# Start-up of the first query group: split input load, bias signs on VectorE, and sign transposes spread over two PSUM banks

A Trainium2 kernel in raw Bass, reviewed for correctness before it was run.

## The reference

~~~python
import numpy as np
import jax
import jax.numpy as jnp
def _softmax(x, axis=-1):
    return jax.nn.softmax(x, axis=axis)
def _gelu(x):
    return jax.nn.gelu(x, approximate=True)
def _silu(x):
    return jax.nn.silu(x)
def _sigmoid(x):
    return jax.nn.sigmoid(x)
def _layernorm(x, axis=-1, eps=1e-05):
    m = jnp.mean(x, axis=axis, keepdims=True)
    v = jnp.var(x, axis=axis, keepdims=True)
    return (x - m) / jnp.sqrt(v + eps)
def _scatter_add(tgt, idx, src, axis=0):
    return tgt.at[idx].add(src)
def _segment_sum(src, seg, n):
    return jax.ops.segment_sum(src, seg, n)
kernel_name = 'mk_seq_postln_d1_jaxref_r4_702da6'
def setup_inputs(seed: int=0):
    np.random.seed(seed)
    _w = jnp.asarray
    def _L0_attn_setup():
        import jax, jax.numpy as jnp
        import numpy as np
        B, T, D = (4, 512, 256)
        def ste_sign(x):
            return jax.lax.stop_gradient(jnp.sign(x) - x) + x
        key = jax.random.key(seed)
        kx, kq, kk, kv = jax.random.split(key, 4)
        return {'x': jax.random.normal(kx, (B, T, D), dtype=jnp.float32), 'bv_q': jax.random.normal(kq, (D,), dtype=jnp.float32) * 0.02, 'bv_k': jax.random.normal(kk, (D,), dtype=jnp.float32) * 0.02, 'bv_v': jax.random.normal(kv, (D,), dtype=jnp.float32) * 0.02}
    _L0_attn_in = _L0_attn_setup()
    def _L0_ffn_setup():
        import math
        import jax, jax.numpy as jnp
        import numpy as np
        CAPACITY_FACTOR = 1.25
        key = jax.random.key(seed)
        ks = jax.random.split(key, 5)
        B, S, H, F, E = (4, 1024, 256, 256, 32)
        scale_in = 1.0 / math.sqrt(H)
        scale_mid = 1.0 / math.sqrt(F)
        return {'x': jax.random.normal(ks[0], (B, S, H), dtype=jnp.float32), 'w_router': jax.random.normal(ks[1], (H, E), dtype=jnp.float32) * scale_in, 'w_gate': jax.random.normal(ks[2], (E, H, F), dtype=jnp.float32) * scale_in, 'w_up': jax.random.normal(ks[3], (E, H, F), dtype=jnp.float32) * scale_in, 'w_down': jax.random.normal(ks[4], (E, F, H), dtype=jnp.float32) * scale_mid}
    _L0_ffn_in = _L0_ffn_setup()
    _d = {'L0_attn_x': _L0_attn_in['x'], 'L0_attn_bv_q': _L0_attn_in['bv_q'], 'L0_attn_bv_k': _L0_attn_in['bv_k'], 'L0_attn_bv_v': _L0_attn_in['bv_v'], 'L0_ffn_w_router': _L0_ffn_in['w_router'], 'L0_ffn_w_gate': _L0_ffn_in['w_gate'], 'L0_ffn_w_up': _L0_ffn_in['w_up'], 'L0_ffn_w_down': _L0_ffn_in['w_down']}
    _x0 = _d['L0_attn_x']
    _d['L0_attn_x'] = jax.random.normal(jax.random.fold_in(jax.random.key(seed), 1), (4, 2048, 256), dtype=_x0.dtype)
    del _x0
    return _d
def reference(L0_attn_x, L0_attn_bv_q, L0_attn_bv_k, L0_attn_bv_v, L0_ffn_w_router, L0_ffn_w_gate, L0_ffn_w_up, L0_ffn_w_down):
    def _L0_attn_ref(x, bv_q, bv_k, bv_v):
        import jax, jax.numpy as jnp
        import numpy as np
        B, T, D = (4, 512, 256)
        def ste_sign(x):
            return jax.lax.stop_gradient(jnp.sign(x) - x) + x
        d = x.shape[-1]
        scale = d ** (-0.5)
        bq = ste_sign(bv_q)
        bk = ste_sign(bv_k)
        bv = ste_sign(bv_v)
        Q = ste_sign(x * bq)
        K = ste_sign(x * bk)
        V = x * bv
        scores = jnp.einsum('btd,bsd->bts', Q, K) * scale
        t = x.shape[1]
        causal = jnp.tril(jnp.ones((t, t), dtype=bool))
        scores = jnp.where(causal, scores, -jnp.inf)
        attn = jax.nn.sigmoid(scores * 4.0)
        attn = jnp.where(causal, attn, 0.0)
        return jnp.einsum('bts,bsd->btd', attn, V)
    def _L0_ffn_ref(x, w_router, w_gate, w_up, w_down):
        import math
        import jax, jax.numpy as jnp
        import numpy as np
        CAPACITY_FACTOR = 1.25
        B, S, H = x.shape
        E = w_gate.shape[0]
        T = B * S
        C = int(math.ceil(CAPACITY_FACTOR * T / E))
        xt = x.reshape(T, H)
        logits = xt @ w_router
        probs = jax.nn.softmax(logits, axis=-1)
        top1 = jnp.argmax(probs, axis=-1)
        gate = jnp.take_along_axis(probs, top1[:, None], axis=1)[:, 0]
        onehot = jax.nn.one_hot(top1, E, dtype=jnp.int32)
        pos = jnp.cumsum(onehot, axis=0)[jnp.arange(T), top1] - 1
        accepted = pos < C
        slot = jnp.where(accepted, top1 * C + pos, E * C)
        buf = jnp.zeros((E * C + 1, H), dtype=x.dtype).at[slot].set(xt)
        buf = buf[:E * C].reshape(E, C, H)
        g = jnp.einsum('ech,ehf->ecf', buf, w_gate)
        u = jnp.einsum('ech,ehf->ecf', buf, w_up)
        y = jnp.einsum('ecf,efh->ech', jax.nn.silu(g) * u, w_down)
        out_tok = y.reshape(E * C, H)[jnp.clip(slot, 0, E * C - 1)]
        out_tok = jnp.where(accepted[:, None], out_tok * gate[:, None], 0.0)
        return (xt + out_tok).reshape(B, S, H)
    x = L0_attn_x
    x = _layernorm(x + _L0_attn_ref(x, L0_attn_bv_q, L0_attn_bv_k, L0_attn_bv_v), axis=-1)
    x = _layernorm(x + _L0_ffn_ref(x, L0_ffn_w_router, L0_ffn_w_gate, L0_ffn_w_up, L0_ffn_w_down), axis=-1)
    return x
_drawn_inputs = setup_inputs
def setup_inputs(seed=0):
    import zlib
    import numpy as np
    out = dict(_drawn_inputs(seed))
    spreads = {}
    factors = {}
    for name, (base, spread) in spreads.items():
        noise = np.random.default_rng([zlib.crc32(name.encode()), seed]).standard_normal(out[name].shape)
        drawn = base * np.exp(spread * noise) if base else spread * noise
        out[name] = jnp.asarray(drawn.astype(out[name].dtype))
    for name, factor in factors.items():
        out[name] = (out[name] * factor).astype(out[name].dtype)
    return out
~~~

## The kernel before

This version passed the check below.

Parts that the change does not touch are left out, as marked.

~~~python
from contextlib import ExitStack
import numpy as np
import concourse.bass as bass
from concourse import mybir
ALU = mybir.AluOpType
ACT = mybir.ActivationFunctionType
AX_X = mybir.AxisListType.X
F32 = mybir.dt.float32
F32R = mybir.dt.float32r
BF16 = mybir.dt.bfloat16
U32 = mybir.dt.uint32
P = 128
EPS = 1e-5
MASKED = -30000.0
SKIP = 65536.0
NOBODY = 1 << 20
GT = 4
GQ = GT * P
WRING = 5
SB = 4
PV = SB
SUM = {0: (4, 4), 1: (13, 13), 2: (23, 24), 3: (40, 40)}
STATS = {3: 1, 0: 6, 1: 17, 2: 25}
NORM = {3: (6, 6, 7, 7), 0: (10, 11, 11, 11), 1: (21, 22, 23, 23), 2: (30, 31, 31, 32)}
TURN = {3: 5, 0: 11, 1: 20, 2: 29}
COPY = {3: 9, 0: 14, 1: 23, 2: 33}
ROUTE = {3: 6, 0: 12, 1: 24, 2: 30}
LCOPY = {3: 9, 0: 16, 1: 28, 2: 34}
LTURN = {3: 6, 0: 13, 1: 26, 2: 31}
PICK = {3: 9, 0: 16, 1: 29, 2: 33}
COUNT = {3: 8, 0: 17, 1: 28, 2: 34}
EXPS = {3: 14, 0: 18, 1: 31, 2: 35}
PLACE = {3: 11, 0: 20, 1: 30, 2: 38}
GATE = {3: (14, 15), 0: (18, 19), 1: (30, 30), 2: (37, 39)}
AHEAD = (0, 1)
SIGN = {2: 0, 3: 17, 0: 25, 1: 37}
PREP = {2: 6, 3: 17, 0: 35, 1: 36}
QUERY = {2: 7, 3: 20, 0: 26, 1: 39}
KEY = {1: (1, 3), 2: (8, 10), 3: (24, 24), 0: (31, 33)}
VHIGH = {2: 13, 3: 26, 0: 34, 1: 39}
def kernel_body(nc, x, bv_q, bv_k, bv_v, w_router, w_gate, w_up, w_down, out):
    B, T, D = x.shape
    E, _, F = w_gate.shape
    NT = B * T // P
    NG = T // GQ
    DC, FC = D // P, F // P
    N_TOK = B * T
    CAP = -(-5 * N_TOK // (4 * E))
    ROW = D + 2
    CT = -(-CAP // P)
    CFULL = CAP // P
    CREST = CAP - CFULL * P
    SLOTS = E * CAP
    ZR = 2
    assert NG == 4 and DC == 2 and FC == 2 and NT == 64 and CREST > 0 and E == 32
    STEPS = [(g, j) for g in range(NG) for j in range(GT * g + GT)]
    OFF = [0, 4, 12, 24]
    NS = len(STEPS)
    END = [OFF[g] + GT * g + GT for g in range(NG)]
    U = 4
    assert (E - 4) % U == 0
    out_rows = out.rearrange("b t d -> (b t) d")
    buf = nc.dram_tensor("expert_rows", [SLOTS, ROW], F32)
    buf_rows = buf.ap()
    with ExitStack() as ctx:
        def sb(name, shape, dt):
            return ctx.enter_context(nc.sbuf_tensor(name, shape, dt))
        def sem(name):
            return ctx.enter_context(nc.semaphore(name))
        ps = ctx.enter_context(nc.psum_tensor("ps", [P, 8, 512], F32))
        ident = sb("ident", [P, P], F32)
        identb = sb("identb", [P, P], BF16)
        tri = sb("tri", [P, P], BF16)
        onesb = sb("onesb", [P, P], BF16)
        maskb = sb("maskb", [P, P], BF16)
        iota_d = sb("iota_d", [P, GT, E], F32)
        tok = sb("tok", [P, GT], U32)
        mhalf = sb("mhalf", [P, GT], F32)
        mone = sb("mone", [P, GT], F32)
        eps4 = sb("eps4", [P, 1], F32)
        bvec = sb("bvec", [P, 2, DC], F32)
        bsgn = sb("bsgn", [P, 2, DC], F32)
        bv_row = sb("bv_row", [P, D], F32)
        qk_sgn = sb("qk_sgn", [P, DC], F32)
        w_r = sb("w_r", [P, DC, E], F32)
        spare = sb("spare", [P, 1], F32)
        xall = sb("xall", [P, NT, D], F32)
        v_hl = sb("v_hl", [P, 2, T // P, D], F32R)
        sgn = sb("sgn", [P, DC, GT, P], BF16)
        q_t = sb("q_t", [P, NG, DC, GQ], BF16)
        k_t = sb("k_t", [P, DC, T], BF16)
        a_buf = sb("a_buf", [P, FC * CAP], F32)
        hl_ring = sb("hl_ring", [P, 2, WRING, GQ], F32R)
        res_even = sb("res", [P, GT, D], F32)
        stats = sb("stats", [P, 2, GT, 6], F32)
        mv = sb("mv", [P, GT, 2], F32)
        small = sb("small", [P, 8, GT], F32)
        xrow = sb("xrow", [P, 2, GT, ROW], F32)
        alone = sb("alone", [P, 2, GT, D], F32)
# ... lines 100 to 110 left out
        UR = 2 * U
        raw = xall[:, 0:6 * UR, :].rearrange("p (s k) f -> p s k f", k=6)
        WK = 5
        w_h, w_l = (v_hl[:, n, 0:WK * 3, :].rearrange("p (s k) f -> p s k f", s=3) for n in range(2))
        r_flat = hl_ring[:, :, :, :].rearrange("p a r t -> p (a r t)")
        XN = DC * 2 * CAP
        x_h, x_l = (r_flat[:, n * 2 * XN:(n + 1) * 2 * XN].rearrange("p (s k t) -> p s k t", s=2, t=2 * CAP)
                    for n in range(2))
        HN = FC * CAP
# ... lines 120 to 125 left out
        RO = CT * ROW
        res_odd = xs[:, :, :, :].rearrange("p s t w -> p (s t w)")[:, RO:RO + GT * D]\
            .rearrange("p (i d) -> p i d", d=D)
        res = (res_even, res_odd)
        z = sb("z", [P, 3, CT, D], F32)
        o_third = sb("o_third", [P, CT, D], F32)
        v_f32 = z[:, :, :, :].rearrange("p a t d -> p (a t) d")[:, 0:GT, :]
        zst = sb("zst", [P, CT, 6], F32)
        zmv = sb("zmv", [P, 3, CT, 2], F32)
        zrs = sb("zrs", [P, 3, 4, CT], F32)
        zq = sb("zq", [P, 5, CT], F32)
        NIDS = 2 * U
        ids = sb("ids", [P, NIDS, CT], U32)
        o_s = (alone[:, 0, 0:CT, :], alone[:, 1, 0:CT, :], o_third[:, :, :])
        x_in = [sem(f"x_in{q}") for q in range(NG)]
        bvec_in = sem("bvec_in")
        bv_row_in = sem("bv_row_in")
        w_r_in = sem("w_r_in")
        zero_step = sem("zero_step")
        zero_out = sem("zero_out")
        consts = sem("consts")
        consts_step = sem("consts_step")
        table_ready = sem("table_ready")
        bsgn_ready = sem("bsgn_ready")
        bv_row_ready = sem("bv_row_ready")
        qksgn_ready = sem("qksgn_ready")
        sgn_ready = sem("sgn_ready")
        vs_ready = sem("vs_ready")
        vs_first = sem("vs_first")
        vh_first = sem("vh_first")
        v_first = sem("v_first")
        vh_ready = sem("vh_ready")
# ... lines 158 to 233 left out
        RN = 8
        logits = ps[:, M0, 0:GT * E].rearrange("p (i e) -> p i e", e=E)
        own_pos, over = (ps[:, M0, (GT + n) * E:(GT + n) * E + GT] for n in range(2))
        def x1_by_act(G, tiles):
            return G * GT + (min(tiles, GT // 2) if isinstance(G, int) and G == B * NG - 1 else tiles)
        def tiles_of(e):
# ... lines 240 to 247 left out
            if e == E - 1 and t == 1:
                return ps[:, 0, 0:D]
            return ps[:, 6 + t // 2, (t % 2) * D:(t % 2 + 1) * D]
        def rest_cols(e):
            return (0, CREST) if e % 2 else (CFULL * P, CAP)
        def own_cols(e):
            return (CREST, CAP) if e % 2 else (0, CFULL * P)
        def cols(k):
            g, j = STEPS[k]
            return g, j, max(0, j - GT * g) * P
        @block.sync
        def _(sp):
            def load_x(b, q):
                src = x[b, q * GQ:(q + 1) * GQ, :].rearrange("(i p) d -> p i d", p=P)
                sp.dma_start(xall[:, bass.ds(b * (T // P) + GT * q, GT), :], src).then_inc(x_in[q], 16)
            load_x(0, 0)
            sp.dma_start(bv_row[:, :], bv_v.partition_broadcast(P)).then_inc(bv_row_in, 16)
            for n, v in enumerate((bv_q, bv_k)):
                sp.dma_start(bvec[:, n, :], v.rearrange("(c p) -> p c", p=P),
                             allow_slow_non_contiguous=True).then_inc(bvec_in, 16)
            load_x(0, 1)
            sp.dma_start(w_r[:, :, :], w_router.rearrange("(c p) e -> p c e", p=P)).then_inc(w_r_in, 16)
            for q in range(2, NG):
                load_x(0, q)
            sp.wait_ge(zero_step, 3)
            zrows = buf_rows.rearrange("(n p r) w -> n p (r w)", p=P, r=ZR)
            for n in range(SLOTS // (P * ZR)):
                sp.dma_start(zrows[n], zero).then_inc(zero_out, 16)
            def store_alone(G, par):
                atleast(sp, alone_ready, G + 1)
                dst = out_rows[bass.ds(G * GQ, GQ), :].rearrange("(i p) d -> p i d", p=P)
                sp.dma_start(dst, alone[:, par, :, :]).then_inc(alone_out[par], 16)
            def turn_signs(b, q):
                sp.wait_ge(sgn_ready, b * NG + q + 1)
                sp.wait_ge(scores_ready, (b - 1) * NS + min(NS, OFF[3] + GT * q + GT))
                sp.dma_start(q_t[:, q, :, :].rearrange("p c (i t) -> p (c i) t", t=P),
                             sgn[:, :, :, :].rearrange("p c i d -> p (c i d)"), transpose=True).then_inc(qt_in, 16)
            def next_x(b, q):
                sp.wait_ge(v_ready, (b - 1) * NG + q + 1)
                sp.wait_ge(sgn_ready, (b - 1) * NG + q + 1)
                load_x(b, q)
            for b in range(1, B):
                G = (b - 1) * NG
# ... lines 291 to 310 left out
            for e in range(U):
                sp.wait_ge(res_ready, 6 * (e + 1))
                load_raw(e)
            turn_signs(B - 1, 3)
# ... lines 315 to 318 left out
            def load_ids(e):
                o = e % NIDS
                sp.dma_start(ids[:, o, 0:CFULL],
                             buf_rows[e * CAP:e * CAP + CFULL * P, D + 1:D + 2].bitcast(U32)
                             .rearrange("(i p) w -> p (i w)", p=P), allow_slow_non_contiguous=True).then_inc(ids_in[o], 16)
                if e % 2:
                    for h in range(2):
                        rows = buf_rows[(e - 1 + h) * CAP + CFULL * P:(e + h) * CAP, D + 1:D + 2].bitcast(U32)
                        sp.dma_start(ids[h * CREST:(h + 1) * CREST, o, CFULL:CT], rows,
                                     allow_slow_non_contiguous=True).then_inc(ids_in[o], 16)
            def load_rest(m):
                for h in range(2):
# ... lines 331 to 334 left out
            for e in range(U, UR):
                sp.wait_ge(res_ready, 6 * (e + 1))
                load_raw(e)
            for q in range(NG - 1):
# ... lines 339 to 369 left out
        def _(pool):
# ... lines 371 to 406 left out
            def rstd(G, par):
# ... lines 408 to 421 left out
                atleast(pool, rstd_step, base + 6, settle=True)
                g_.tensor_scalar(small[:, 4, :], small[:, 3, :], EPS / 4, None, ALU.add).then_inc(rstd_step, 1)
                atleast(pool, rstd_step, base + 7, settle=True)
                g_.tensor_tensor(small[:, 5, :], small[:, 4, :], mhalf[:, :], ALU.pow).then_inc(rstd_step, 1)
# ... lines 426 to 432 left out
            def token_numbers(G, par):
                g_.tensor_copy(xrow[:, par, :, D + 1].bitcast(U32), tok[:, :]).then_inc(tok_step, 1)
                atleast(pool, tok_step, G * 2 + 1, settle=True)
                g_.tensor_scalar(tok[:, :], tok[:, :], float(GQ), None, ALU.add).then_inc(tok_step, 1)
                atleast(pool, tok_step, G * 2 + 2, settle=True)
            def scatter(G, par):
# ... lines 439 to 466 left out
                rstd(n + 2, 0)
                values_low(b, 3)
                if not last:
                    values_signed(b + 1, 0)
                rows_alone(n + 2, 2 * b + 1, 0)
                token_numbers(n + 2, 0)
                scatter(n + 1, 1)
                if not last:
                    values_low(b + 1, 0)
                    pool.wait_ge(gate_step, 3 * (n + 2) + 2)
                    values_signed(b + 1, 1)
                if not last:
                    scatter(n + 2, 0)
            pool.wait_ge(consts, 11)
            pool.wait_ge(bv_row_ready, 1)
            pool.wait_ge(x_in[0], 16)
            g_.tensor_tensor(v_f32[:, 0:1, :], xall[:, 0:1, :], bv_row[:, :].unsqueeze(1), ALU.mult)\
                .then_inc(vs_first, 1)
            pool.wait_ge(key_first, 1)
            g_.tensor_tensor(v_f32[:, 1:GT, :], xall[:, 1:GT, :],
                             bv_row[:, :].unsqueeze(1).broadcast_to([P, GT - 1, D]), ALU.mult).then_inc(vs_ready, 1)
            pool.wait_ge(v_first, 1)
            pool.wait_ge(v_ready, 1)
            values_signed(0, 1)
            values_low(0, 1)
            batch(0, True, False)
            for b in range(1, B - 1):
                batch(b, False, False)
            batch(B - 1, False, True)
            last = (B - 1) * NG
            def second_rstd(R, n):
                e, p = R * U + n, n % 2
                ct, q = CFULL + p, e % 3
                pool.wait_ge(zmv_ready, tiles_to(e + 1))
                g_.tensor_scalar(zrs[:, q, 0, 0:ct], zmv[:, q, 0:ct, 1], EPS / 4, None, ALU.add).then_inc(zr_step, 1)
                g_.tensor_tensor(zrs[:, q, 3, 0:ct], zmv[:, q, 0:ct, 0], mone[:, 0:ct], ALU.mult).then_inc(zr_step, 1)
                pool.wait_ge(zr_step, 3 * e + 2)
# ... lines 504 to 506 left out
                g_.tensor_tensor(zrs[:, q, 2, 0:ct], zrs[:, q, 3, 0:ct], zrs[:, q, 1, 0:ct], ALU.mult)\
                    .then_inc(zrs_ready, 1)
            def store(R, n, tiles):
                e, p = R * U + n, n % 2
                pool.wait_ge(ids_in[e % NIDS], 16 * (1 + 2 * p) * (e // NIDS + 1))
# ... lines 512 to 541 left out
            for R in range((E - 4) // U):
                for n in range(3, 3 + U):
                    turn(R, n)
            RL = (E - 4) // U
            turn(RL, 3)
            store(RL, 1, range(1))
            second_rstd(RL, 2)
            store(RL, 1, tiles_of(1)[1:])
            store(RL, 2, tiles_of(2))
            store(RL, 3, tiles_of(3))
            for o in range(E - 3, E):
                pool.wait_ge(os_out[o % 3], stored(o))
        @block.scalar
        def _(act):
            s_ = nc.scalar
            act.wait_ge(consts, 11)
            s_.activation(spare[:, :], spare[:, :], ACT.Sigmoid).then_inc(table_ready, 1)
            def signs(b, q):
                act.wait_ge(x_in[q], (b + 1) * 16)
                if b > 0:
                    atleast(act, qt_in, 16 * ((b - 1) * NG + q))
                atleast(act, sgn_turned, min(b * NG + q, NG))
                s_.activation(sgn[:, :, :, :].rearrange("p c i d -> p i c d"),
                              xall[:, bass.ds(b * (T // P) + GT * q, GT), :].rearrange("p i (c d) -> p i c d", d=P),
                              ACT.Sign)\
                    .then_inc(sgn_ready, 1)
            def values_high(b, q):
                act.wait_ge(vs_ready, b * NG + q + 1)
                atleast(act, pv_done, (b - 1) * NS + OFF[3] + GT * q + GT)
                s_.activation(v_hl[:, 0, GT * q:GT * q + GT, :], v_f32, ACT.Copy).then_inc(vh_ready, 1)
            def weights(b, k):
                g, j, lo = cols(k)
# ... lines 574 to 578 left out
                s_.activation(ps[:, k % SB, lo:GQ], ps[:, k % SB, lo:GQ], ACT.Sigmoid, scale=0.25)\
                    .then_inc(a_ready, 1)
            def normalise(G, turn, par, tiles=range(GT)):
                act.wait_ge(rstd_step, G * RN + 4)
                atleast(act, scattered[par], turn * 16 * GT)
                for i in tiles:
                    s_.activation(xrow[:, par, i, 0:D], res[par][:, i, :], ACT.Identity,
                                  bias=small[:, 7, i:i + 1], scale=small[:, 1, i:i + 1]).then_inc(x1_ready, 1)
            def copy_x1t(G, chunks=range(DC)):
                act.wait_ge(x1_turned, G + 1)
                atleast(act, lgt_done, G)
                for c in chunks:
                    s_.activation(x1_t[:, c, :], ps[:, M0 + c, :], ACT.Copy).then_inc(x1t_ready, 1)
            def copy_lgt(G):
                act.wait_ge(lgt_done, G + 1)
                atleast(act, logits_done, G)
                s_.activation(lg_t[:, :], ps[:, M0, 0:P], ACT.Copy).then_inc(lgt_ready, 1)
            def gates(G):
                act.wait_ge(below_ready, G + 1)
                atleast(act, gate_ready, G)
                s_.activation(sg[:, 0, :, :], below[:, :, :], ACT.Sigmoid).then_inc(sg_ready, 1)
                s_.activation(sg[:, 1, :, :], below[:, :, :], ACT.Sigmoid, scale=-1.0).then_inc(sg_ready, 1)
            def high_weights(R, n):
                e, s, p = R * U + n, (R * U + n) % UR, n % 2
                act.wait_ge(raw_in[s], 48 * (e // UR + 1))
                atleast(act, y_done, tiles_to(e - 2) if e > 2 else 0)
                atleast(act, wl_ready, e - 2)
                s_.activation(w_h[:, e % 3, :, :], raw[:, s, 0:WK, :], ACT.Copy).then_inc(wh_ready, 1)
            def batch(b, first, last):
                for k in range(NS):
# ... lines 609 to 623 left out
                    if first and k == 0:
                        signs(0, 1)
                    if first and k == 5:
                        values_high(0, 1)
                    for q in range(NG):
                        if q in AHEAD and last:
                            continue
                        bb = b + 1 if q in AHEAD else b
                        if k == (max(SIGN[q], 4) if first else SIGN[q]):
                            signs(bb, q)
                        if k == VHIGH[q]:
                            values_high(bb, q)
                    if last and k in (NS - 4, NS - 2):
                        act.wait_ge(pv_done, (B - 1) * NS + OFF[3] + 2 * WK)
                        high_weights(0, (k - NS + 4) // 2)
            signs(0, 0)
            act.wait_ge(bvec_in, 32)
            s_.activation(bsgn[:, :, :], bvec[:, :, :], ACT.Sign).then_inc(bsgn_ready, 1)
            act.wait_ge(bv_row_in, 16)
            s_.activation(bv_row[:, :], bv_row[:, :], ACT.Sign).then_inc(bv_row_ready, 1)
            act.wait_ge(qksgn_ready, 1)
            act.wait_ge(qt_ready, 1)
            s_.activation(k_t[:, 0, 0:GQ], q_t[:, 0, 0, :], ACT.Copy, scale=qk_sgn[:, 0:1]).then_inc(kt_ready, 1)
            act.wait_ge(vs_first, 1)
            s_.activation(v_hl[:, 0, 0:1, :], v_f32[:, 0:1, :], ACT.Copy).then_inc(vh_first, 1)
            batch(0, True, False)
            for b in range(1, B - 1):
                batch(b, False, False)
            batch(B - 1, False, True)
            act.wait_ge(table_ready, 1)
            s_.activation(spare[:, :], spare[:, :], ACT.Exp).then_inc(table_ready, 1)
            normalise(B * NG - 1, 2 * B - 1, 1, range(GT // 2))
            copy_x1t(B * NG - 1, range(1))
            copy_lgt(B * NG - 1)
            act.wait_ge(below_ready, B * NG)
            act.wait_ge(gate_ready, B * NG - 1)
            s_.activation(quot[:, :, :], below[:, :, :], ACT.Exp).then_inc(exp_ready, 1)
            act.wait_ge(table_ready, 2)
            s_.activation(spare[:, :], spare[:, :], ACT.Silu).then_inc(table_ready, 1)
            for par in range(2):
                act.wait_ge(scattered[par], 16 * GT * B * NG // 2)
# ... lines 665 to 677 left out
            def silu(R, n, f):
                e = R * U + n
                act.wait_ge(gu_done, FC * e + f + 1)
                atleast(act, hp_ready if f == 0 else h_ready, e)
                s_.activation(act_s[:, f, :], ps[:, 2 + 2 * f, 0:CAP], ACT.Silu).then_inc(silu_ready, 1)
            def high_hidden(R, n):
                e, p = R * U + n, n % 2
                lo, hi = own_cols(e)
                act.wait_ge(hp_ready, e + 1)
                atleast(act, y_done, tiles_to(e - 1) if e > 1 else 0)
                s_.activation(act_q[:, e % U, :], ps[:, 3, slice(*rest_cols(e))], ACT.Copy).then_inc(hr_ready, 1)
                s_.activation(act_r[:, p, 0, :], ps[:, 3, lo:hi], ACT.Copy).then_inc(hh_ready, 1)
            def second_norm(R, n):
                e, p = R * U + n, n % 2
# ... lines 692 to 695 left out
                for t in tiles_of(e)[e == E - 1:]:
                    s_.activation(o_s[q][:, t, :], z[:, q, t, :], ACT.Identity,
                                  bias=zrs[:, q, 2, t:t + 1], scale=zrs[:, q, 1, t:t + 1]).then_inc(os_ready, 1)
            def turn(R, n, ahead=True):
                if ahead and n >= 1:
# ... lines 701 to 708 left out
            act.wait_ge(xs_turned, 1)
            s_.activation(x_h[:, 0, 0, 0:CT * P], ps[:, 0, 0:CT * P], ACT.Copy).then_inc(xh_ready, 1)
            turn(0, 0)
            turn(0, 1)
# ... lines 713 to 717 left out
            RL = (E - 4) // U
            turn(RL, 2)
            turn(RL, 3, ahead=False)
            act.wait_ge(table_ready, 3)
            s_.activation(spare[:, :], spare[:, :], ACT.Sqrt).then_inc(table_ready, 1)
            second_norm(RL, 2)
            act.wait_ge(zmv_ready, tiles_to(E))
            s_.activation(zq[:, 1, :], zmv[:, (E - 1) % 3, :, 1], ACT.Sqrt, bias=eps4[:, 0:1]).then_inc(root_ready, 1)
            second_norm(RL, 3)
        @block.tensor
        def _(pe):
            mm = nc.tensor.matmul
            def keep_warm(n, bank=0, moving=q_t[:, 0, 0, :]):
                for _ in range(n):
                    mm(ps[:, bank, 0:moving.shape[-1]], onesb[:, :], moving, start=True, stop=True)
            def scores(b, k):
                g, j, lo = cols(k)
                n = b * NS + k
                if j == 0:
                    if b == 0:
                        pe.wait_ge(qt_ready, g + 1)
                    else:
                        pe.wait_ge(qt_in, 16 * ((b - 1) * NG + g + 1))
                if j == GT * g:
                    if n == 0:
                        pe.wait_ge(key_first, 1)
                    pe.wait_ge(kt_ready, DC * (b * NG + g + 1) - 1)
                atleast(pe, al_ready, n - SB + 1)
                o = ps[:, k % SB, lo:GQ]
                diag = j >= GT * g
                for c in range(DC):
                    last = mm(o, k_t[:, c, j * P:(j + 1) * P], q_t[:, g, c, lo:GQ],
                              start=(c == 0), stop=(c == DC - 1 and not diag))
                if diag:
                    last = mm(ps[:, k % SB, lo:lo + P], identb[:, :], maskb[:, :], start=False, stop=True)
                last.then_inc(scores_ready, 1)
            def values(b, k):
                g, j, lo = cols(k)
                n = b * NS + k
                r = k % WRING
                if n == 0:
# ... lines 759 to 772 left out
                last.then_inc(pv_done, 1)
            def turn_signs(b, q):
                n = b * NG + q
                pe.wait_ge(sgn_ready, n + 1)
                o = ps[:, M1, :].bitcast(BF16).rearrange("p (c t) -> p c t", c=DC)
                for c in range(DC):
                    for i in range(GT):
                        last = nc.tensor.transpose(o[:, c, i * P:(i + 1) * P], sgn[:, c, i, :],
                                                   identb[:, :])
                last.then_inc(sgn_turned, 1)
            def turn_x1(G, par):
                for i in range(GT):
# ... lines 785 to 801 left out
            def turn_logits(G):
                pe.wait_ge(lgt_ready, G + 1)
                nc.tensor.transpose(ps[:, M0, 0:GT * E], lg_t[:, :], ident[:, :]).then_inc(logits_done, 1)
            def counts(G):
                pe.wait_ge(hot_ready, G + 1)
# ... lines 807 to 815 left out
            def batch(b, first, last):
                for k in range(NS):
# ... lines 818 to 830 left out
                    for g in (3, 0, 1, 2):
                        if g == 3 and first:
                            continue
                        G = (b - 1 if g == 3 else b) * NG + g
                        if k == TURN[g]:
                            prepared = NG if b > 0 else 2 + sum(PREP[q] < k for q in (2, 3))
                            atleast(pe, slot_ready, G)
                            pe.wait_ge(qt_ready, prepared)
                            turn_x1(G, g % 2)
                        if k == ROUTE[g]:
                            router(G)
                        if k == LTURN[g]:
                            turn_logits(G)
                        if k == COUNT[g]:
                            counts(G)
                    for q in range(NG):
                        if first and k == PREP[q] and q not in AHEAD:
                            pe.wait_ge(qt_ready, q)
                            turn_signs(0, q)
            pe.wait_ge(consts, 11)
            keep_warm(28, moving=identb[:, :])
            turn_signs(0, 0)
            keep_warm(12, moving=identb[:, :])
            for k in range(SB):
                scores(0, k)
            keep_warm(5, bank=M0)
            batch(0, True, False)
            for b in range(1, B - 1):
                batch(b, False, False)
            batch(B - 1, False, True)
            G = B * NG - 1
            pe.wait_ge(al_ready, B * NS)
            keep_warm(22)
            pe.wait_ge(slot_ready, G)
            for c in range(DC):
                for i in (2, 0, 3, 1):
                    if i < GT // 2:
# ... lines 868 to 870 left out
                    turned = nc.tensor.transpose(ps[:, M0 + c, i * P:(i + 1) * P],
                                                 xrow[:, 1, i, c * P:(c + 1) * P], ident[:, :])
                turned.then_inc(x1_turned, 1)
            router(G)
            turn_logits(G)
# ... lines 876 to 956 left out
            pe.wait_ge(zmv_clear, 1)
            turn_x(0, 0)
            keep_warm(2, bank=M0)
            turn(0, 0)
            turn(0, 1)
            for R in range((E - 4) // U):
                for n in range(2, 2 + U):
                    turn(R, n)
            RL = (E - 4) // U
            turn(RL, 2)
            turn(RL, 3, ahead=False)
            down(RL, 3)
        @block.vector
        def _(dve):
            v_ = nc.vector
            dve.wait_ge(bsgn_ready, 1)
            v_.tensor_tensor(qk_sgn[:, :], bsgn[:, 0, :], bsgn[:, 1, :], ALU.mult).then_inc(qksgn_ready, 1)
            v_.memset(hot[:, 0, GT, :], 0.0).then_inc(seen_ready, 1)
            dve.wait_ge(qksgn_ready, 1)
            dve.wait_ge(consts, 11)
            def queries(b, q):
                n = b * NG + q
                dve.wait_ge(sgn_turned, n + 1)
                o = ps[:, M1, :].bitcast(BF16).rearrange("p (c t) -> p c t", c=DC)
                v_.tensor_copy(q_t[:, q, :, :], o).then_inc(qt_ready, 1)
            def keys(b, q, c):
                if b == 0:
                    dve.wait_ge(qt_ready, q + 1)
                else:
                    dve.wait_ge(qt_in, 16 * ((b - 1) * NG + q + 1))
                v_.tensor_scalar(k_t[:, c, q * GQ:(q + 1) * GQ], q_t[:, q, c, :], qk_sgn[:, c:c + 1], None, ALU.mult)\
                    .then_inc(kt_ready, 1)
            def low(b, k):
                g, j, lo = cols(k)
# ... lines 991 to 995 left out
                v_.tensor_tensor(hl_ring[:, 1, r, lo:GQ], ps[:, k % SB, lo:GQ],
                                 hl_ring[:, 0, r, lo:GQ].bitcast(F32), ALU.subtract).then_inc(al_ready, 1)
            def residual(G, i, done, par):
                dve.wait_ge(pv_done, done)
                atleast(dve, x1_ready, (G - 1) * GT)
                v_.tensor_tensor(res[par][:, i:i + 2, :], ps[:, PV + i // 2, :].rearrange("p (i d) -> p i d", d=D),
                                 xall[:, bass.ds(G * GT + i, 2), :], ALU.add).then_inc(res_ready, 2)
            def row_statistics(G, i, par):
                dve.wait_ge(res_ready, G * GT + i + 2)
# ... lines 1005 to 1012 left out
            SN = 7
            def pick(G, part):
                base = G * SN
                if part == 0:
# ... lines 1017 to 1020 left out
                    v_.tensor_tensor(below[:, :, :], logits, top[:, :].unsqueeze(2).broadcast_to([P, GT, E]),
                                     ALU.subtract).then_inc(below_ready, 1)
                    return
                dve.wait_ge(below_ready, G + 1)
# ... lines 1025 to 1062 left out
            def place_and_gate(G, par):
# ... lines 1064 to 1070 left out
                dve.wait_ge(gate_step, 3 * G + 1)
                v_.tensor_scalar(rt[:, 1, :], rt[:, 1, :], 2.0, None, ALU.mult).then_inc(gate_step, 1)
                dve.wait_ge(route_step, base + 1)
                v_.tensor_scalar(over, own_pos, CAP + 0.5, SKIP, ALU.is_gt, ALU.mult).then_inc(route_step, 1)
                v_.scalar_tensor_tensor(out=rt[:, 0, :], in0=topd[:, :], scalar=-float(CAP), in1=own_pos,
                                        op0=ALU.mult, op1=ALU.add).then_inc(route_step, 1)
# ... lines 1077 to 1081 left out
            def low_weights(R, n):
                e, s, p = R * U + n, (R * U + n) % UR, n % 2
                dve.wait_ge(wh_ready, e + 1)
                v_.tensor_tensor(w_l[:, e % 3, :, :], raw[:, s, 0:WK, :], w_h[:, e % 3, :, :].bitcast(F32),
                                 ALU.subtract).then_inc(wl_ready, 1)
            def add_pair(b, g, i):
                residual(b * NG + g, i, b * NS + END[g] - GT + i + 2, g % 2)
                if i > 0:
                    row_statistics(b * NG + g, i - 2, g % 2)
            def batch(b, first, last):
                for k in range(NS):
                    low(b, k)
                    if first and k == 0:
                        dve.wait_ge(vh_ready, 1)
                        v_.tensor_tensor(v_hl[:, 1, 1:GT, :], v_f32[:, 1:GT, :], v_hl[:, 0, 1:GT, :].bitcast(F32),
                                         ALU.subtract).then_inc(v_ready, 1)
                    if first and k == 2:
                        queries(0, 1)
# ... lines 1100 to 1105 left out
                    for g in (3, 0, 1, 2):
                        if g == 3 and first:
                            continue
                        G = (b - 1 if g == 3 else b) * NG + g
                        if k == STATS[g]:
                            statistics(G, g % 2)
                        if k in (PICK[g], PICK[g] + 1):
                            pick(G, k - PICK[g])
                        late = last and g == NG - 2
                        if k == PLACE[g] and not late:
                            place(G, g % 2)
                        for part in range(2):
                            if k == GATE[g][part] and not (late and part == 1):
                                gate(G, g % 2, part)
                    for q in range(NG):
                        if first and k == QUERY[q] and q not in AHEAD:
                            queries(0, q)
                        for c in range(DC):
                            if k == (max(KEY[q][c], 3) if first else KEY[q][c]) and not (q == 0 and last):
                                keys(b + 1 if q == 0 else b, q, c)
            queries(0, 0)
            dve.wait_ge(qt_ready, 1)
            v_.tensor_scalar(k_t[:, 1, 0:GQ], q_t[:, 0, 1, :], qk_sgn[:, 1:2], None, ALU.mult).then_inc(key_first, 1)
            dve.wait_ge(vh_first, 1)
            v_.tensor_tensor(v_hl[:, 1, 0:1, :], v_f32[:, 0:1, :], v_hl[:, 0, 0:1, :].bitcast(F32), ALU.subtract)\
                .then_inc(v_first, 1)
            dve.wait_ge(vs_ready, 1)
            v_.tensor_copy(v_hl[:, 0, 1:GT, :], v_f32[:, 1:GT, :]).then_inc(vh_ready, 1)
            batch(0, True, False)
            for b in range(1, B - 1):
                batch(b, False, False)
            batch(B - 1, False, True)
            G = B * NG - 1
            residual(G, 0, B * NS - GT + 2, 1)
            row_statistics(G, 0, 1)
            residual(G, 2, B * NS, 1)
            statistics(G, 1)
            place(G - 1, 0)
            dve.wait_ge(rstd_step, G * RN + 2 + 1)
            dve.wait_ge(scattered[1], (2 * B - 1) * 16 * GT)
            for i in range(GT // 2, GT):
                v_.tensor_scalar(xrow[:, 1, i, 0:D], res[1][:, i, :], mv[:, i, 0:1], small[:, 1, i:i + 1],
                                 ALU.subtract, ALU.mult).then_inc(x1_late, 1)
            gate(G - 1, 0, 1)
            dve.wait_ge(x1_turned, G + 2)
            dve.wait_ge(logits_done, G)
            v_.tensor_copy(x1_t[:, 1, :], ps[:, M0 + 1, :]).then_inc(x1t_late, 1)
            pick(G, 0)
            pick(G, 1)
# ... lines 1155 to 1160 left out
            def low_x(R, n):
# ... lines 1162 to 1166 left out
                v_.tensor_tensor(x_l[:, e // 2 % 2, :, lo:lo + w], ps[:, 0:DC, 0:w],
                                 x_h[:, e // 2 % 2, :, lo:lo + w].bitcast(F32), ALU.subtract).then_inc(xl_ready, 1)
            def hidden(R, n, f):
                e, p = R * U + n, n % 2
# ... lines 1171 to 1177 left out
            def low_hidden(R, n):
# ... lines 1179 to 1181 left out
                v_.tensor_tensor(act_r[:, p, 1, :], ps[:, 3, lo:hi], act_r[:, p, 0, :].bitcast(F32),
                                 ALU.subtract).then_inc(hl_ready, 1)
            def z_statistics(e, t):
                dve.wait_ge(z_step, tiles_to(e) + t + 1)
                v_.bn_stats(zst[:, t, :], z[:, e % 3, t, :]).then_inc(zst_step, 1)
            def combine(R, n, between=None):
                e, p = R * U + n, n % 2
                m, q = e // 2, e % 3
# ... lines 1190 to 1234 left out
            RL = (E - 4) // U
# ... lines 1236 to 1257 left out
_INS = ["L0_attn_x", "L0_attn_bv_q", "L0_attn_bv_k", "L0_attn_bv_v", "L0_ffn_w_router", "L0_ffn_w_gate",
        "L0_ffn_w_up", "L0_ffn_w_down"]
_OUTS = [((4, 2048, 256), "float32")]
def kernel(**inputs):
# ... lines 1262 to 1267 left out
    for name in _INS:
        a = _np.ascontiguousarray(inputs[name])
        arrays[f"in_{name}_dram"] = a
        args.append(nc.dram_tensor(f"in_{name}_dram", a.shape, _mybir.dt.from_np(a.dtype), kind="ExternalInput").ap())
    for i, (shape, dtype) in enumerate(_OUTS):
        dt = _mybir.dt.from_np(_np.dtype(dtype))
        args.append(nc.dram_tensor(f"out_{i}_dram", shape, dt, kind="ExternalOutput").ap())
# ... lines 1275 to 1279 left out
~~~

## The change

The change shortens the path from kernel start to the first score matmul. The first 512 rows of `x` arrive as two DMAs, so signs and transposes of the first half can begin while the second half is still in flight, and the bias vectors load from the ACT queue instead of behind `x` on SP. VectorE computes the bias signs with comparisons. The two transposed chunks land in separate PSUM banks, so ScalarE and VectorE can each build one half of `q_t` and `k_t` in parallel, directly from PSUM.

~~~diff
--- before.py
+++ after.py
@@ -79,9 +79,11 @@
         mone = sb("mone", [P, GT], F32)
         eps4 = sb("eps4", [P, 1], F32)
         bvec = sb("bvec", [P, 2, DC], F32)
         bsgn = sb("bsgn", [P, 2, DC], F32)
+        bneg = sb("bneg", [P, 2, DC], F32)
         bv_row = sb("bv_row", [P, D], F32)
+        bv_neg = sb("bv_neg", [P, D], F32)
         qk_sgn = sb("qk_sgn", [P, DC], F32)
         w_r = sb("w_r", [P, DC, E], F32)
         spare = sb("spare", [P, 1], F32)
         xall = sb("xall", [P, NT, D], F32)
@@ -137,9 +139,13 @@
         NIDS = 2 * U
         ids = sb("ids", [P, NIDS, CT], U32)
         o_s = (alone[:, 0, 0:CT, :], alone[:, 1, 0:CT, :], o_third[:, :, :])
         x_in = [sem(f"x_in{q}") for q in range(NG)]
+        x_half = sem("x_half")
         bvec_in = sem("bvec_in")
+        bias_step = sem("bias_step")
+        sgn_half = sem("sgn_half")
+        q_first = sem("q_first")
         bv_row_in = sem("bv_row_in")
         w_r_in = sem("w_r_in")
         zero_step = sem("zero_step")
         zero_out = sem("zero_out")
@@ -259,13 +265,11 @@
         def _(sp):
             def load_x(b, q):
                 src = x[b, q * GQ:(q + 1) * GQ, :].rearrange("(i p) d -> p i d", p=P)
                 sp.dma_start(xall[:, bass.ds(b * (T // P) + GT * q, GT), :], src).then_inc(x_in[q], 16)
-            load_x(0, 0)
-            sp.dma_start(bv_row[:, :], bv_v.partition_broadcast(P)).then_inc(bv_row_in, 16)
-            for n, v in enumerate((bv_q, bv_k)):
-                sp.dma_start(bvec[:, n, :], v.rearrange("(c p) -> p c", p=P),
-                             allow_slow_non_contiguous=True).then_inc(bvec_in, 16)
+            for h, landed in enumerate((x_half, x_in[0])):
+                src = x[0, h * GQ // 2:(h + 1) * GQ // 2, :].rearrange("(i p) d -> p i d", p=P)
+                sp.dma_start(xall[:, h * GT // 2:(h + 1) * GT // 2, :], src).then_inc(landed, 16)
             load_x(0, 1)
             sp.dma_start(w_r[:, :, :], w_router.rearrange("(c p) e -> p c e", p=P)).then_inc(w_r_in, 16)
             for q in range(2, NG):
                 load_x(0, q)
@@ -478,12 +482,13 @@
                 if not last:
                     scatter(n + 2, 0)
             pool.wait_ge(consts, 11)
             pool.wait_ge(bv_row_ready, 1)
-            pool.wait_ge(x_in[0], 16)
+            pool.wait_ge(x_half, 16)
             g_.tensor_tensor(v_f32[:, 0:1, :], xall[:, 0:1, :], bv_row[:, :].unsqueeze(1), ALU.mult)\
                 .then_inc(vs_first, 1)
             pool.wait_ge(key_first, 1)
+            pool.wait_ge(x_in[0], 16)
             g_.tensor_tensor(v_f32[:, 1:GT, :], xall[:, 1:GT, :],
                              bv_row[:, :].unsqueeze(1).broadcast_to([P, GT - 1, D]), ALU.mult).then_inc(vs_ready, 1)
             pool.wait_ge(v_first, 1)
             pool.wait_ge(v_ready, 1)
@@ -553,8 +558,12 @@
                 pool.wait_ge(os_out[o % 3], stored(o))
         @block.scalar
         def _(act):
             s_ = nc.scalar
+            for n, v in enumerate((bv_q, bv_k)):
+                act.dma_start(bvec[:, n, :], v.rearrange("(c p) -> p c", p=P),
+                              allow_slow_non_contiguous=True).then_inc(bvec_in, 16)
+            act.dma_start(bv_row[:, :], bv_v.partition_broadcast(P)).then_inc(bv_row_in, 16)
             act.wait_ge(consts, 11)
             s_.activation(spare[:, :], spare[:, :], ACT.Sigmoid).then_inc(table_ready, 1)
             def signs(b, q):
                 act.wait_ge(x_in[q], (b + 1) * 16)
@@ -635,16 +644,17 @@
                             values_high(bb, q)
                     if last and k in (NS - 4, NS - 2):
                         act.wait_ge(pv_done, (B - 1) * NS + OFF[3] + 2 * WK)
                         high_weights(0, (k - NS + 4) // 2)
-            signs(0, 0)
-            act.wait_ge(bvec_in, 32)
-            s_.activation(bsgn[:, :, :], bvec[:, :, :], ACT.Sign).then_inc(bsgn_ready, 1)
-            act.wait_ge(bv_row_in, 16)
-            s_.activation(bv_row[:, :], bv_row[:, :], ACT.Sign).then_inc(bv_row_ready, 1)
+            for tiles, landed, done in ((slice(0, GT // 2), x_half, sgn_half), (slice(GT // 2, GT), x_in[0], sgn_ready)):
+                act.wait_ge(landed, 16)
+                s_.activation(sgn[:, :, tiles, :].rearrange("p c i d -> p i c d"),
+                              xall[:, tiles, :].rearrange("p i (c d) -> p i c d", d=P), ACT.Sign).then_inc(done, 1)
+            turned = ps[:, M0, :].bitcast(BF16)[:, 0:GQ]
+            act.wait_ge(sgn_turned, 1)
+            s_.activation(q_t[:, 0, 0, :], turned, ACT.Copy).then_inc(q_first, 1)
             act.wait_ge(qksgn_ready, 1)
-            act.wait_ge(qt_ready, 1)
-            s_.activation(k_t[:, 0, 0:GQ], q_t[:, 0, 0, :], ACT.Copy, scale=qk_sgn[:, 0:1]).then_inc(kt_ready, 1)
+            s_.activation(k_t[:, 0, 0:GQ], turned, ACT.Copy, scale=qk_sgn[:, 0:1]).then_inc(kt_ready, 1)
             act.wait_ge(vs_first, 1)
             s_.activation(v_hl[:, 0, 0:1, :], v_f32[:, 0:1, :], ACT.Copy).then_inc(vh_first, 1)
             batch(0, True, False)
             for b in range(1, B - 1):
@@ -739,8 +749,9 @@
                     else:
                         pe.wait_ge(qt_in, 16 * ((b - 1) * NG + g + 1))
                 if j == GT * g:
                     if n == 0:
+                        pe.wait_ge(q_first, 1)
                         pe.wait_ge(key_first, 1)
                     pe.wait_ge(kt_ready, DC * (b * NG + g + 1) - 1)
                 atleast(pe, al_ready, n - SB + 1)
                 o = ps[:, k % SB, lo:GQ]
@@ -847,10 +858,16 @@
                         if first and k == PREP[q] and q not in AHEAD:
                             pe.wait_ge(qt_ready, q)
                             turn_signs(0, q)
             pe.wait_ge(consts, 11)
-            keep_warm(28, moving=identb[:, :])
-            turn_signs(0, 0)
+            keep_warm(12, moving=identb[:, :])
+            pe.wait_ge(sgn_half, 1)
+            for i in range(GT):
+                if i == GT // 2:
+                    pe.wait_ge(sgn_ready, 1)
+                for c in range(DC):
+                    turned = nc.tensor.transpose(ps[:, M0 + c, :].bitcast(BF16)[:, i * P:(i + 1) * P], sgn[:, c, i, :], identb[:, :])
+            turned.then_inc(sgn_turned, 1)
             keep_warm(12, moving=identb[:, :])
             for k in range(SB):
                 scores(0, k)
             keep_warm(5, bank=M0)
@@ -968,8 +985,18 @@
             down(RL, 3)
         @block.vector
         def _(dve):
             v_ = nc.vector
+            dve.wait_ge(bvec_in, 32)
+            v_.tensor_scalar(bneg[:, :, :], bvec[:, :, :], 0.0, None, ALU.is_lt).then_inc(bias_step, 1)
+            dve.wait_ge(bias_step, 1)
+            v_.scalar_tensor_tensor(out=bsgn[:, :, :], in0=bvec[:, :, :], scalar=0.0, in1=bneg[:, :, :],
+                                    op0=ALU.is_gt, op1=ALU.subtract).then_inc(bsgn_ready, 1)
+            dve.wait_ge(bv_row_in, 16)
+            v_.tensor_scalar(bv_neg[:, :], bv_row[:, :], 0.0, None, ALU.is_lt).then_inc(bias_step, 1)
+            dve.wait_ge(bias_step, 2)
+            v_.scalar_tensor_tensor(out=bv_row[:, :], in0=bv_row[:, :], scalar=0.0, in1=bv_neg[:, :],
+                                    op0=ALU.is_gt, op1=ALU.subtract).then_inc(bv_row_ready, 1)
             dve.wait_ge(bsgn_ready, 1)
             v_.tensor_tensor(qk_sgn[:, :], bsgn[:, 0, :], bsgn[:, 1, :], ALU.mult).then_inc(qksgn_ready, 1)
             v_.memset(hot[:, 0, GT, :], 0.0).then_inc(seen_ready, 1)
             dve.wait_ge(qksgn_ready, 1)
@@ -1122,11 +1149,12 @@
                             queries(0, q)
                         for c in range(DC):
                             if k == (max(KEY[q][c], 3) if first else KEY[q][c]) and not (q == 0 and last):
                                 keys(b + 1 if q == 0 else b, q, c)
-            queries(0, 0)
-            dve.wait_ge(qt_ready, 1)
-            v_.tensor_scalar(k_t[:, 1, 0:GQ], q_t[:, 0, 1, :], qk_sgn[:, 1:2], None, ALU.mult).then_inc(key_first, 1)
+            turned = ps[:, M1, :].bitcast(BF16)[:, 0:GQ]
+            dve.wait_ge(sgn_turned, 1)
+            v_.tensor_copy(q_t[:, 0, 1, :], turned).then_inc(qt_ready, 1)
+            v_.tensor_scalar(k_t[:, 1, 0:GQ], turned, qk_sgn[:, 1:2], None, ALU.mult).then_inc(key_first, 1)
             dve.wait_ge(vh_first, 1)
             v_.tensor_tensor(v_hl[:, 1, 0:1, :], v_f32[:, 0:1, :], v_hl[:, 0, 0:1, :].bitcast(F32), ALU.subtract)\
                 .then_inc(v_first, 1)
             dve.wait_ge(vs_ready, 1)
~~~

## The check

The check is the build for the chip, then a run in the instruction-level simulator with its race detector on. The run must end, and the outputs must be finite and agree with the reference within bounds. The ways it can end:

A. it passes
B. a data race: two accesses to the same memory (SBUF, PSUM or DRAM) that nothing orders, a PSUM bank conflict among them
C. a semaphore race: a wait that different increments can meet, or an increment or clear that is not ordered with a wait and can change what the wait sees
D. deadlock or hang: instructions wait on each other for ever, whether the build finds the cycle, the simulator stops, or the run times out
E. NaN or inf turns up in an output or on the way
F. wrong values: finite, but they differ from the reference by more than the check allows
G. a read of memory that was never written or still holds another tile's data, or an access out of bounds
H. the build refuses the kernel: no space, an operand or instruction that the hardware rules do not allow, or a check of the builder such as low-precision accumulation
I. the chip stops the program with an error

## The review, before the run

**PSUM bank M0, the least trusted place.** This bank is new to the sign turn. PE writes chunk 0 there and ACT reads it twice, once into `q_t[:, 0, 0, :]` (`q_first`) and once into `k_t[:, 0, 0:GQ]` (`kt_ready`). PE then overwrites it with `keep_warm(5, bank=M0)`.
- The `keep_warm` follows `scores(0, 0)`. At n = 0 that call waits `q_first` 1, `key_first` 1 and `kt_ready` at DC*(0+0+1)-1 = 1.
- The first `kt_ready` increment can only be ACT's. DVE's `keys` run in `batch`, behind scores. Both ACT reads have therefore finished.
- The `keep_warm(12, moving=identb[:, :])` before the scores writes bank 0, which nobody is reading.

**PSUM bank M1.** DVE now reads it twice without a wait between the reads: the copy (`qt_ready`) and the `k_t` product (`key_first`), which used to read SBUF.
- The next writer is `turn_signs(0, 1)` inside `batch`. PE has passed `key_first` in `scores(0, 0)` by then, so guarding on `qt_ready` alone does no harm.
- ACT on M0 and DVE on M1 are different banks, so there is no collision. This needs M1 = M0 + 1, which banks 6 and 7 and the existing `ps[:, M0 + c, :]` uses support.

**Transposes.** PE waits `sgn_half` before tiles 0 and 1 and `sgn_ready` before tiles 2 and 3. The single `sgn_turned` increment sits on the last transpose, and PE completes in order. Each bank receives 4 × 128 bf16 columns, exactly the 512 that are read, with aligned pairs and no unwritten bytes.

**`q_t` and `k_t`.** The four halves are covered by `qt_ready`, `q_first`, `kt_ready` and `key_first`, all awaited before the first matmul. `qt_ready` still rises by one for group 0, so later counts (`g + 1`, `pe.wait_ge(qt_ready, q)`) hold. The later DMA into `q_t[:, 0]` waits on `scores_ready`.

**`sgn`.** `sgn_ready` rises once for (0, 0). `signs(0, 1)` overwrites the buffer only after `sgn_turned` 1, which ACT has already waited for.

**Split load.** Rows 0:256 go to tiles 0:2 and rows 256:512 to tiles 2:4.
- `x_in[0]` still gets 16 per batch.
- The next increment of `x_in[0]` comes from `next_x(1, 0)`, gated by `v_ready` and `sgn_ready`. Both follow the Pool and ACT waits at 16, so no wait can be met by the wrong DMA.
- Pool reads tile 0 after `x_half`, and tiles 1:4 after both semaphores.
- The later DVE residual read is ordered through ACT, PE and `pv_done`.

**Bias signs.** `bvec_in` is awaited at 32, the sum of both DMAs.
- `(v > 0) - (v < 0)` gives exactly ±1 or 0, the same as Sign.
- `bias_step` 1 and 2 order each mask before its use. They also put the read of `bv_row` before its in-place rewrite.
- `bsgn_ready` and `bv_row_ready` each rise once, now from DVE.
- All operands start at partition 0, so the VectorE hazard of two inputs starting in different quadrants does not arise.

**Deadlock.** ACT issues the bias DMAs before any wait, so DVE's first waits are satisfied.
- ACT then depends on `consts`, `x_half`, `x_in[0]`, PE's `sgn_turned`, DVE's `qksgn_ready` and Pool's `vs_first`.
- PE's transposes depend only on ACT and `consts`.
- Pool needs `bv_row_ready` before `vs_first`, and DVE produces it without needing Pool.
- No cycle exists.

**Build.** ACT may issue a plain DMA.
- ScalarE and VectorE may read bf16 from PSUM, as the Trainium skill's PSUM page allows; both outputs go to SBUF.
- The slices match: `[P, 2, 2, 128]` on both sides of the half signs, and `[P, 512]` for the copies.
- Four semaphores are added.
- SBUF grows by about 1 KiB per partition. A rough sum of the visible buffers plus guesses for the hidden ones is near 200 KiB against about 208 usable. Hidden lines keep this from being exact, so it is the main residual doubt.

Chances: A 0.91, B 0.03, C 0.01, D 0.01, E 0.005, F 0.01, G 0.005, H 0.015, I 0.005.

Forecast: A

## The result

The version passed the check. It also gave the right result on a Trainium2 chip.

## An earlier try

An earlier version of this change failed with a data race:

~~~text
PsumBankConflict: PSUM bank conflict (core 0): DVE READ(ps) and the earlier Activation READ(ps) both use PSUM bank 7, partitions 0-31, and nothing orders them: the earlier instruction is Activation instruction #8 and engine DVE is only synchronized with Activation instructions through #6. Two engines may not access one 2048-byte PSUM bank within the same 32-partition quadrant at the same time, reads included and whether or not their bytes overlap (here partitions 0-127 on Activation and 0-127 on DVE): the bank is one single-ported RAM per partition and the hardware does not arbitrate. On trn2 the NEFF runs to completion and NRT reports TRAINIUM_NC_ERROR_TYPE_PSUM_COLLISION (NRT_EXEC_COMPLETED_WITH_ERR, code 1004), a colliding read can return corrupted data and a colliding Activation or DVE write is mostly dropped; measured for every pairing of a PE write, an Activation read or write and a DVE read or write in one block, clean across quadrants and across banks. Order the two with a semaphore wait, or put them on different banks. (neuron-cc's scheduler fences such pairs, in a pass concourse does not run; Tile serializes the accesses to each PSUM bank.)
[cut]
~~~

From that version to this one:

~~~diff
--- before.py
+++ after.py
@@ -643,23 +643,23 @@
                         if k == VHIGH[q]:
                             values_high(bb, q)
                     if last and k in (NS - 4, NS - 2):
                         act.wait_ge(pv_done, (B - 1) * NS + OFF[3] + 2 * WK)
                         high_weights(0, (k - NS + 4) // 2)
             for tiles, landed, done in ((slice(0, GT // 2), x_half, sgn_half), (slice(GT // 2, GT), x_in[0], sgn_ready)):
                 act.wait_ge(landed, 16)
                 s_.activation(sgn[:, :, tiles, :].rearrange("p c i d -> p i c d"),
                               xall[:, tiles, :].rearrange("p i (c d) -> p i c d", d=P), ACT.Sign).then_inc(done, 1)
-            turned = ps[:, M1, :].bitcast(BF16).rearrange("p (c t) -> p c t", c=DC)
+            turned = ps[:, M0, :].bitcast(BF16)[:, 0:GQ]
             act.wait_ge(sgn_turned, 1)
-            s_.activation(q_t[:, 0, 0, :], turned[:, 0, :], ACT.Copy).then_inc(q_first, 1)
+            s_.activation(q_t[:, 0, 0, :], turned, ACT.Copy).then_inc(q_first, 1)
             act.wait_ge(qksgn_ready, 1)
-            s_.activation(k_t[:, 0, 0:GQ], turned[:, 0, :], ACT.Copy, scale=qk_sgn[:, 0:1]).then_inc(kt_ready, 1)
+            s_.activation(k_t[:, 0, 0:GQ], turned, ACT.Copy, scale=qk_sgn[:, 0:1]).then_inc(kt_ready, 1)
             act.wait_ge(vs_first, 1)
             s_.activation(v_hl[:, 0, 0:1, :], v_f32[:, 0:1, :], ACT.Copy).then_inc(vh_first, 1)
             batch(0, True, False)
             for b in range(1, B - 1):
                 batch(b, False, False)
             batch(B - 1, False, True)
             act.wait_ge(table_ready, 1)
             s_.activation(spare[:, :], spare[:, :], ACT.Exp).then_inc(table_ready, 1)
             normalise(B * NG - 1, 2 * B - 1, 1, range(GT // 2))
@@ -854,25 +854,24 @@
                             turn_logits(G)
                         if k == COUNT[g]:
                             counts(G)
                     for q in range(NG):
                         if first and k == PREP[q] and q not in AHEAD:
                             pe.wait_ge(qt_ready, q)
                             turn_signs(0, q)
             pe.wait_ge(consts, 11)
             keep_warm(12, moving=identb[:, :])
-            o = ps[:, M1, :].bitcast(BF16).rearrange("p (c t) -> p c t", c=DC)
             pe.wait_ge(sgn_half, 1)
             for i in range(GT):
                 if i == GT // 2:
                     pe.wait_ge(sgn_ready, 1)
                 for c in range(DC):
-                    turned = nc.tensor.transpose(o[:, c, i * P:(i + 1) * P], sgn[:, c, i, :], identb[:, :])
+                    turned = nc.tensor.transpose(ps[:, M0 + c, :].bitcast(BF16)[:, i * P:(i + 1) * P], sgn[:, c, i, :], identb[:, :])
             turned.then_inc(sgn_turned, 1)
             keep_warm(12, moving=identb[:, :])
             for k in range(SB):
                 scores(0, k)
             keep_warm(5, bank=M0)
             batch(0, True, False)
             for b in range(1, B - 1):
                 batch(b, False, False)
             batch(B - 1, False, True)
@@ -1145,22 +1144,22 @@
                         for part in range(2):
                             if k == GATE[g][part] and not (late and part == 1):
                                 gate(G, g % 2, part)
                     for q in range(NG):
                         if first and k == QUERY[q] and q not in AHEAD:
                             queries(0, q)
                         for c in range(DC):
                             if k == (max(KEY[q][c], 3) if first else KEY[q][c]) and not (q == 0 and last):
                                 keys(b + 1 if q == 0 else b, q, c)
-            turned = ps[:, M1, :].bitcast(BF16).rearrange("p (c t) -> p c t", c=DC)
+            turned = ps[:, M1, :].bitcast(BF16)[:, 0:GQ]
             dve.wait_ge(sgn_turned, 1)
-            v_.tensor_copy(q_t[:, 0, 1, :], turned[:, 1, :]).then_inc(qt_ready, 1)
-            v_.tensor_scalar(k_t[:, 1, 0:GQ], turned[:, 1, :], qk_sgn[:, 1:2], None, ALU.mult).then_inc(key_first, 1)
+            v_.tensor_copy(q_t[:, 0, 1, :], turned).then_inc(qt_ready, 1)
+            v_.tensor_scalar(k_t[:, 1, 0:GQ], turned, qk_sgn[:, 1:2], None, ALU.mult).then_inc(key_first, 1)
             dve.wait_ge(vh_first, 1)
             v_.tensor_tensor(v_hl[:, 1, 0:1, :], v_f32[:, 0:1, :], v_hl[:, 0, 0:1, :].bitcast(F32), ALU.subtract)\
                 .then_inc(v_first, 1)
             dve.wait_ge(vs_ready, 1)
             v_.tensor_copy(v_hl[:, 0, 1:GT, :], v_f32[:, 1:GT, :]).then_inc(vh_ready, 1)
             batch(0, True, False)
             for b in range(1, B - 1):
                 batch(b, False, False)
             batch(B - 1, False, True)
~~~

## Which parts matter

Each of these was run through the same check:

- the change without its part at lines 557 to 646 (from `act.wait_ge(consts, 11)`) of the kernel before: deadlocked ("DeadlockException: Deadlock detected! / simulate(): machine quiescent with 48 timeline(s) still parked — deadlock: /   core 0 I-100: parked on SemWait { wait: SyncWait { sync_type: semaphore, id: 125, ant_name: Some("v_ready"), wait_mode: sem_ge_imm, wait_value: Some(1), wait_reg: None }, receive_overhead_ns: 0 }")
- the change without its part at lines 972 to 1128 (from `dve.wait_ge(bsgn_ready, 1)`) of the kernel before: deadlocked ("DeadlockException: Deadlock detected! / simulate(): machine quiescent with 11 timeline(s) still parked — deadlock: /   core 0 I-100: parked on SemWait { wait: SyncWait { sync_type: semaphore, id: 125, ant_name: Some("v_ready"), wait_mode: sem_ge_imm, wait_value: Some(1), wait_reg: None }, receive_overhead_ns: 0 }")

## Why

**Two readers of the sign transposes.** ACT and DVE are both released by `sgn_turned` 1, and nothing then orders one against the other.
- The earlier try put both chunks in `ps[:, M1, :]`. It failed on bank 7 with a DVE read against an Activation read, although the two read different bytes.
- The version that passed writes `ps[:, M0 + c, :]`, so ACT reads chunk 0 from M0 and DVE reads chunk 1 from M1. Of the two versions shown, only the place in PSUM where these transposes land and are read differs: chunk 0 moves to M0, and chunk 1 stays in bank 7 but moves to its start.

The failure message names bank 7, so M1 is bank 7. DVE reads chunk 1 where PE wrote it as `M0 + 1`, and the values were right, so M0 is bank 6.

**Reuse of M0.** `keep_warm(5, bank=M0)` overwrites what ACT has just read.
- In PE's order it stands after the four `scores(0, k)`. At n = 0, `scores` waits `q_first` 1, `key_first` 1 and `kt_ready` 1.
- ACT's second read of M0 raises `kt_ready`, so both reads are over by then.
- Moving that `keep_warm` ahead of the scores would let PE write a bank that ACT may still be reading (not run).
- `q_first` may be redundant, because ACT's `kt_ready` instruction follows the `q_t` copy in program order. The evidence does not settle this (not run).

**Reuse of M1.** DVE's `k_t` product can still be reading PSUM after `qt_ready` has risen. PE waits `key_first` in `scores(0, 0)` before it enters `batch`, so a later sign turn into M1 comes after that read. A guard on `qt_ready` alone would leave the product uncovered (not run).

**Moved producers.** The two runs with a part left out show that the pieces depend on each other.
- Without the ACT part, no `act.dma_start` of a bias remains and SP's copies of the bias loads are gone, so `bvec_in` has no producer. DVE waits for it at 32 as its first instruction. `sgn_half` also has no producer, and PE waits for it after `keep_warm(12, ...)`.
- Without the DVE part, DVE starts at `dve.wait_ge(bsgn_ready, 1)`, but ACT no longer raises that semaphore. `bv_row_ready` has no producer either, and Pool waits for it before `vs_first`.
- Both runs report a wait on `v_ready` 1. That count is raised by DVE in `batch`, which DVE never reaches. The message does not name the engine that waits.

**Split load.** Each half has its own semaphore, `x_half` or `x_in[0]`.
- ACT waits 16 on each. Pool waits `x_half` for tile 0 and `x_in[0]` for the rest.
- `x_in[0]` still rises by 16 per batch, so `(b + 1) * 16` stays right.
- With both halves on one semaphore, a wait at 16 could be met by a mixture of the two DMAs, and the batch count would be off by 16 (not run).

**Bias signs.** `(v > 0) - (v < 0)` gives 1, 0 or -1. `bias_step` 1 and 2 order each mask before its use, and also before `bv_row` is rewritten in place.

**Not settled.** No run measures how much time the start-up saves. The SBUF total cannot be summed from the printed lines; the build shows only that it fits. `bneg` and `bv_neg` add 16 + 1024 bytes per partition.

## On a chip

A simulator pass does not prove how the silicon behaves, for example for VectorE reading `bneg` straight after writing it; the Trainium skill's VectorE page says that such a read without a semaphore can be stale on trn2, and here `dve.wait_ge(bias_step, 1)` stands between the two. For this version the question is closed as far as one result goes: it gave the right result on a Trainium2 chip. How much faster the start became rests on nothing shown.

## The review in hindsight

The forecast was right. The deciding step was "ACT on M0 and DVE on M1 are different banks, so there is no collision": the earlier try failed on exactly that point, with both readers on bank 7. The review also ordered `keep_warm(5, bank=M0)` behind ACT's reads by counting `kt_ready` to 1. Its remark that "ACT issues the bias DMAs before any wait, so DVE's first waits are satisfied" names a dependency that is lost in the run without the ACT part.

There is one inconsistency. The review called SBUF space "the main residual doubt", resting on guesses for hidden buffers, yet gave a refused build 0.015 and a data race 0.03. Its "about 1 KiB" of growth is 1040 bytes per partition by the declared shapes. The review also took `M1 = M0 + 1` as supported rather than shown; the printed failure message and the correct values confirm it.

## What to carry to other kernels

When work on one PSUM result is split between two engines, check the bank and not only the bytes: two reads on different engines, released by the same semaphore and not ordered by anything else, conflict if they share a bank and quadrant, as the earlier try showed. Giving each reader its own bank removes that conflict, but then look for the next writer of the bank newly used and find the wait that covers the last read of it. When a producer moves from one engine to another, list every semaphore it used to raise and confirm that each is still raised as often as its waiters count on, by an engine that does not itself first wait on them; both runs with a part left out ended in deadlock.
